# A change to a kernel

A Trainium2 kernel in raw Bass for eight cores. Each change is traced through the code before it is run; then its result is given, and at the end why.

## The inputs

From the reference program:

~~~python
kernel_name = 'mk_sandwich_d1_jaxref_r8_49f40a'
~~~

The reference program's inputs, by name, type and shape, before any split over the cores:

~~~text
L0_attn_x: float32 [8, 512, 128]
L0_attn_w_qkv: float32 [128, 6144]
L0_attn_w_out: float32 [1024, 128]
L0_ffn_router_W: float32 [128, 15]
L0_ffn_router_b: float32 [15]
L0_ffn_sW1: float32 [128, 128]
L0_ffn_sb1: float32 [128]
L0_ffn_sW2: float32 [128, 128]
L0_ffn_sb2: float32 [128]
L0_ffn_eW1: float32 [15, 128, 128]
L0_ffn_eb1: float32 [15, 128]
L0_ffn_eW2: float32 [15, 128, 128]
L0_ffn_eb2: float32 [15, 128]
~~~

## The kernel

This version passes the check below. Parts that the changes do not touch are left out, as marked.

~~~python
from contextlib import ExitStack
import concourse.bass as bass
from concourse import mybir
CORES = 8
P = 128
S, D = 512, 128
H = 8
NT = S // P
E = 15
EA = E + 1
EP = 16
TOPK = 3
# ... lines 13 to 18 left out
QKVS = dict(qu=0, ku=1, vu=2, q=3, k=4, v=5)
HALVES = [(0, NT // 2), (NT // 2, NT)]
# ... lines 21 to 29 left out
def runs_of(u):
    heads = [h for h, _ in UNITS[u]]
    return [(h, heads.index(h), heads.index(h) + heads.count(h)) for h in sorted(set(heads))]
# ... lines 33 to 100 left out
HALF_TILES = NT // 2
W1_PARTS = 4
def tile(t, to=None):
    return slice(t * P, (t + 1 if to is None else to) * P)
def castle_moe(nc, x, w_qkv, w_out, router_w, router_b, s_w1, s_b1, s_w2, s_b2, e_w1, e_b1, e_w2, e_b2, out):
    ALU, ACT, AX = mybir.AluOpType, mybir.ActivationFunctionType, mybir.AxisListType
    ctx = ExitStack()
    with ctx:
        def sb(name, shape, dt=F32):
            return ctx.enter_context(nc.sbuf_tensor(name, shape, dt))
        vu = sb("vu", [P, NT, H * D])
        hidden = vu[:, :, :].rearrange("p t n -> p (t n)").rearrange("p (e n) -> p e n", e=EA)
        vp_hi, vp_lo = sb("vp_hi", [P, NT - 1, H * D], F32R), sb("vp_lo", [P, NT - 1, H * D], F32R)
        MID_TILE, LAST_TILE = (hi - 1 for _, hi in HALVES)
# ... lines 115 to 145 left out
        wv_hi, wv_lo = sb("wv_hi", [P, H * D], F32R), sb("wv_lo", [P, H * D], F32R)
        wu_hi, wu_lo = sb("wu_hi", [P, H * D], F32R), sb("wu_lo", [P, H * D], F32R)
# ... lines 148 to 150 left out
        w_raw = dict(vu=work[:, 5 * 1024:6 * 1024], qu=work[:, 6 * 1024:7 * 1024], ku=vp_whole[MID_TILE][:, :],
                     q=vp_whole[LAST_TILE][:, :], k=w2_flat[:, 0:1024], v=w2_flat[:, 1024:2048])
        b1_raw, b1 = sb("b1_raw", [P, D]), sb("b1", [P, EA])
        b2 = sb("b2", [P, D])
        rw = sb("rw", [P, EP])
        rb = sb("rb", [P, E])
        ident, quarter = sb("ident", [P, P]), sb("quarter", [P, NT, P])
        x_in = sb("x_in", [P, NT, D])
        xn = sb("xn", [P, NT, D])
        x1n = xn
        xn_t, xn_hi, xn_lo = sb("xn_t", [P, S]), sb("xn_hi", [P, S], F32R), sb("xn_lo", [P, S], F32R)
        q_hi, q_lo, qu_t = sb("q_hi", [P, S], F32R), sb("q_lo", [P, S], F32R), sb("qu_t", [P, S])
        qu_hi, qu_lo = sb("qu_hi", [P, S], F32R), sb("qu_lo", [P, S], F32R)
        q_first = sb("q_first", [P, 2, P])
        neg_max, row_sum, row_inv = sb("neg_max", [P, NT]), sb("row_sum", [P, NT]), sb("row_inv", [P, NT])
        stats, mv = sb("stats", [P, NT, 6]), sb("mv", [P, NT, 2])
        var_eps, rstd, half_power = sb("var_eps", [P, NT]), sb("rstd", [P, NT]), sb("half_power", [P, NT])
        y_t, y_hi, y_lo = xn_t, qu_hi, qu_lo
        top, route_sum, route_inv = sb("top", [P, NT]), sb("route_sum", [P, NT]), sb("route_inv", [P, NT])
        N_MAX = 8
        logits, gates = sb("logits", [P, NT, E]), sb("gates", [P, NT, E + N_MAX - TOPK])
        top8, chosen, others = sb("top8", [P, NT, N_MAX]), sb("chosen", [P, NT, N_MAX]), sb("others", [P, NT, E + N_MAX - TOPK])
        cw, cw_t = qu_t[:, :].rearrange("p (t e) -> p t e", t=NT), sb("cw_t", [P, S])
        bank = [ctx.enter_context(nc.psum_tensor(f"bank{n}", [P, 512], F32)) for n in range(8)]
# ... lines 175 to 181 stand in the diff
        HID_BANK = [b_la, *b_rows]
        YE_BANK = [*b_pt, b_att]
        LAST_BANK = [b_u, b_q]
        b_tokens = [b_pt[1], b_q]
# ... lines 186 to 201 stand in the diff
            logits_made logits_shifted gates_exped route_step cw_ready
            cwt_made cwt_moved bias_made bias_moved hid_made hid_ready ye_made ye_added ye_weighed shared_added shared_joined ffn_normed ffn_centred result_ready tile_ready last_ye""".split()
        s = {n: ctx.enter_context(nc.semaphore(n)) for n in names + ["w_vu_right"] + ["w_" + n for n in QKVS]}
        def p_blocks(dst, src, u, slots):
            if len(slots) == 2 and len(runs_of(u)) == 2:
                at = p_place(u, slots[-1], 0) * P
                yield dst[:, at:at + 2 * P], src[:, 0:2 * P]
                return
            at = 0
            for c in sorted(slots):
                tiles, place = UNITS[u][c][1] + 1, p_place(u, c, 0)
                n = min(tiles, NT - 1)
                step = p_place(u, c, 1) - place
                first = min(place, P_TILES - step * n)
                blocks = dst[:, first * P:(first + step * n) * P].rearrange("p (j q) -> p j q", j=n)
                yield (blocks[:, :, (place - first) * P:(place - first + 1) * P],
                       src[:, at:at + n * P].rearrange("p (j q) -> p j q", j=n))
                at += tiles * P
        def by_head(queries, heads):
            return queries[:, :].rearrange("p (h n) -> p h n", h=heads)
        def of_heads(queries, c):
            return by_head(queries, 2)[:, :, tile(c)]
        def split_queries(u):
            heads = len(runs_of(u))
            return heads, S // heads - (P if first_slots(u) else 0)
        def row_place(u, n):
            c = rows_of(u)[n]
            w = (UNITS[u][c][1] + 1) * P
            at = n % 2 * S // 2 if short_rows(u) else 0
            return b_rows[n // 2 if short_rows(u) else n % 2][:, at:at + w]
        def p_bank(u, g):
            return (b_pt[0], b_pt[1], b_q, b_pt[0] if u == LAST else b_u)[g]
        block = ctx.enter_context(nc.Block())
        xv = x.rearrange("(t p) d -> p t d", p=P)
        ov = out.rearrange("(t p) d -> p t d", p=P)
        order = ["qu", "ku", "q", "k", "v"]
        products = [("mu", 0, 1), ("mq", 2, 3), ("wv", 4, None)]
# ... lines 239 to 245 stand in the diff
            at = QKVS["vu"] * 1024
            sp.dma_start(w_raw["vu"][:, columns(0)], w_qkv[:, at:at + 512]).then_inc(s["w_vu"], 16)
            sp.dma_start(w_raw["vu"][:, columns(1)], w_qkv[:, at + 512:at + 1024]).then_inc(s["w_vu_right"], 16)
            for n in order:
                sp.dma_start(w_raw[n], w_qkv[:, QKVS[n] * 1024:(QKVS[n] + 1) * 1024]).then_inc(s["w_" + n], 16)
            sp.dma_start(wo_raw[:, :, :], w_out.rearrange("(h p) n -> p h n", p=P)).then_inc(s["wo_loaded"], 16)
            sp.dma_start(w1_raw[:, 0:E, :], e_w1.rearrange("e d n -> d e n")).then_inc(s["ffn_loaded"], 16)
            sp.dma_start(w1_raw[:, E, :], s_w1).then_inc(s["ffn_loaded"], 16)
            sp.wait_ge(s["wt_made"], 2 * len(order))
            sp.dma_start(w2[:, 0:E, :], e_w2.rearrange("e d n -> d e n")).then_inc(s["ffn_loaded"], 16)
            sp.dma_start(w2[:, E, :], s_w2).then_inc(s["ffn_loaded"], 16)
            sp.wait_ge(s["pads_made"], 2)
            sp.dma_start(b1_raw[0:E, :], e_b1).then_inc(s["ffn_loaded"], 16)
            sp.dma_start(b1_raw[E:EA, :], s_b1.rearrange("(a n) -> a n", a=1)).then_inc(s["ffn_loaded"], 16)
            sp.dma_start(b2[0:E, :], e_b2).then_inc(s["ffn_loaded"], 16)
            sp.dma_start(b2[E:EA, :], s_b2.rearrange("(a n) -> a n", a=1)).then_inc(s["ffn_loaded"], 16)
            sp.dma_start(rw[:, 0:E], router_w).then_inc(s["ffn_loaded"], 16)
            sp.dma_start(rb[:, :], router_b.partition_broadcast(P)).then_inc(s["rb_loaded"], 16)
            lo, hi = HALVES[0]
            sp.wait_ge(s["result_ready"], 1)
            sp.dma_start(ov[:, lo:hi, :], result[:, lo:hi, :]).then_inc(s["stored"], 16)
            t = HALVES[1][0]
            sp.wait_ge(s["tile_ready"], 1)
            sp.dma_start(ov[:, t, :], result[:, t, :]).then_inc(s["stored"], 16)
            sp.wait_ge(s["stored"], 16 * 3)
        @block.gpsimd
        def _(pool):
# ... lines 273 to 310 left out
            def join_values(half):
                c = slice(half * 512, half * 512 + 512)
                pool.wait_ge(s["val_moved_v"], VALUES_V.index(8 + 2 * MID_TILE + half) + 1)
                g.tensor_tensor(vp_whole[MID_TILE][:, c], vp_hi[:, MID_TILE, c].bitcast(F32), vp_lo[:, MID_TILE, c].bitcast(F32), ALU.add)\
                    .then_inc(s["mid_made"], 1)
            def join_turned(n):
                t = tile(*HALVES[n])
                pool.wait_ge(s["ylo_made"], n + 1)
                g.tensor_tensor(y_t[:, t], y_hi[:, t].bitcast(F32), y_lo[:, t].bitcast(F32), ALU.add).then_inc(s["y_joined"], 1)
            def split_w1(part):
                pool.wait_ge(s["w1_hi_made"], part + 1)
                e = slice(part * EA // W1_PARTS, (part + 1) * EA // W1_PARTS)
                g.tensor_tensor(w1_lo[:, e, :], w1_raw[:, e, :], w1_hi[:, e, :].bitcast(F32), ALU.subtract)\
                    .then_inc(s["w1_lo_made"], 1)
            def add_shared(n, e):
                lo, hi = HALVES[n]
                k = SHARED_ORDER.index((n, e))
                pool.wait_ge(s["bias_moved"], n + 1)
                pool.wait_ge(s["ye_weighed"], HALF_TILES * (k + 1))
                if k:
                    pool.wait_ge(s["shared_added"], k)
                w = weighed[:, HALF_TILES * (k % 2):HALF_TILES * (k % 2 + 1), :]
                g.tensor_tensor(shared[:, lo:hi, :], shared[:, lo:hi, :], w, ALU.add).then_inc(s["shared_added"], 1)
            def make_result(n):
                lo, hi = HALVES[n]
                pool.wait_ge(s["rstd_made"], norms[0])
                for t in range(lo, hi):
                    last = g.tensor_scalar(normed[:, t, :], ffn[:, t, :], mv[:, t, 0:1], rstd[:, t:t + 1], ALU.subtract, ALU.mult)
# ... lines 339 to 354 stand in the diff
            for u in range(NU):
                unit(u)
                if u < 2:
                    join_values(u)
                elif u < 2 + W1_PARTS:
                    split_w1(u - 2)
                if u == 2:
                    pad_gates()
                if u == LAST:
                    join_turned(0)
            for stage, n, e in FFN_STEPS:
                if stage in ("att_stats", "x1_stats", "finish"):
                    inverse_root(*HALVES[n])
                elif stage == "x1_turned":
                    join_turned(n)
                elif stage == "result":
                    make_result(n)
                elif stage == "expert" and e in SHARED[n]:
                    add_shared(n, e)
        @block.tensor
        def _(pe):
            mm = nc.tensor.matmul
            def mm3(dst, a_hi, a_lo, c_hi, c_lo, start=True, stop=True, skip=False):
                mm(dst, a_lo, c_hi, start=start, stop=False, skip_group_check=skip)
                mm(dst, a_hi, c_lo, start=False, stop=False, skip_group_check=skip)
                return mm(dst, a_hi, c_hi, start=False, stop=stop, skip_group_check=skip)
            def value_group(k):
# ... lines 382 to 403 stand in the diff
                else:
                    pe.wait_ge(s["val_moved_a"], VALUES_A.index(k) + 1)
            def project(dst, hi_part, lo_part, u, made):
                for h, a, b in runs_of(u):
                    c, t = slice(h * D, (h + 1) * D), tile(UNITS[u][a][1], UNITS[u][b - 1][1] + 1)
                    last = mm3(dst[:, tile(a, b)], hi_part[:, c], lo_part[:, c], xn_hi[:, t], xn_lo[:, t])
                last.then_inc(s[made], 1)
            def project_u(u):
                project(b_u, mu_hi, mu_lo, u, "u_made")
            def project_q(u):
                project(b_q, mq_hi, mq_lo, u, "q_made")
            def lookahead_logits(u):
                pe.wait_ge(s["u_moved"], u + 1)
                if u:
                    pe.wait_ge(s["silu_made"], u)
                if len(runs_of(u)) == 1:
                    for c, (_, t) in enumerate(UNITS[u]):
                        last = mm(b_la[:, tile(c)], xn_t[:, tile(t)], qu_t[:, tile(c)], start=True, stop=True)
                else:
                    for c in range(HALF_TILES):
                        t = tile(UNITS[u][c][1])
                        last = mm3(of_heads(b_la, c), xn_hi[:, t], xn_lo[:, t], of_heads(qu_hi, c), of_heads(qu_lo, c))
                last.then_inc(s["quku_made"], 1)
            def lookahead_sum(u):
                pe.wait_ge(s["la_made"], u + 1)
                for c, (h, t) in enumerate(UNITS[u]):
                    last = mm(b_la[:, tile(c)], la_t[:, c, :], vu[:, t, h * D:(h + 1) * D], start=True, stop=True)
                last.then_inc(s["su_made"], 1)
            def score_row(u, n):
# ... lines 433 to 436 left out
                if c in first_slots(u):
                    last = mm(row_place(u, n), q_first[:, first_slots(u).index(c), :], xn_t[:, 0:w], start=True, stop=True)
                else:
                    last = mm3(row_place(u, n), q_hi[:, tile(c)], q_lo[:, tile(c)], xn_hi[:, 0:w], xn_lo[:, 0:w])
                last.then_inc(s["row_made"], 1)
            def transpose_rows(u, g):
                slots = groups_of(u)[g]
                pe.wait_ge(s["row_normed"], NT * u + rows_of(u).index(slots[-1]) + 1)
# ... lines 445 to 448 left out
                elif g == 3:
# ... lines 450 to 456 left out
            def attend(u, products):
                early, late = attends_of(u) if products else ([], [])
                for (h, a, b), j in products:
                    t = max(j, UNITS[u][a][1])
                    c0 = a + t - UNITS[u][a][1]
                    c, at = slice(h * D, (h + 1) * D), p_place(u, c0, j) * P
                    done = ((h, a, b), j) == late[-1] and u in HALF_DONE
                    if j == UNITS[u][b - 1][1]:
                        if j == MID_TILE:
                            pe.wait_ge(s["mid_made"], 2)
                        last = mm(b_att[:, tile(j)], vp_whole[j][:, c], p_last[u % 2][:, b // HALF_TILES - 1, :],
                                  start=False, stop=done, skip_group_check=True)
                    else:
                        last = mm3(b_att[:, tile(t, t + b - c0)], vp_hi[:, j, c], vp_lo[:, j, c],
# ... lines 471 to 474 left out
            def unit(u):
# ... lines 476 to 491 left out
                if u + 2 < NU:
                    project_u(u + 2)
# ... lines 494 to 507 left out
                if u == 0:
                    value_group(14)
                    value_group(15)
# ... lines 511 to 539 left out
            def router_logits(n):
                lo, hi = HALVES[n]
                pe.wait_ge(s["y_joined"], n + 1)
                for t in range(lo, hi):
                    last = mm(b_tail[n][:, t * EP:(t + 1) * EP], y_t[:, tile(t)], rw[:, :], start=True, stop=True)
# ... lines 545 to 552 left out
            def gate_bias(n):
                lo, hi = HALVES[n]
                pe.wait_ge(s["cwt_moved"], n + 1)
                pe.wait_ge(s["hid_ready"], HIDDEN_ORDER.index((n, E)) + 1)
                for t in range(lo, hi):
                    mm(b_tail[n][:, tile(t)], cw_t[:, tile(t)], b2[:, :], start=True, stop=False)
                    last = mm(b_tail[n][:, tile(t)], hidden[:, E, tile(t - lo)], w2[:, E, :], start=False, stop=True)
                last.then_inc(s["bias_made"], 1)
            def hidden_layer(n, e):
                lo, hi = HALVES[n]
                k, w = HIDDEN_ORDER.index((n, e)), (hi - lo) * P
                if e == E:
                    pe.wait_ge(s["ylo_made"], n + 1)
                    pe.wait_ge(s["w1_lo_made"], W1_PARTS)
# ... lines 567 to 570 left out
                mm3(HID_BANK[k % len(HID_BANK)][:, 0:w], w1_hi[:, e, :], w1_lo[:, e, :], y_hi[:, tile(lo, hi)], y_lo[:, tile(lo, hi)])\
                    .then_inc(s["hid_made"], 1)
            def output_layer(n, e):
                lo, hi = HALVES[n]
                k = EXPERT_ORDER.index((n, e))
                pe.wait_ge(s["hid_ready"], HIDDEN_ORDER.index((n, e)) + 1)
                if k >= len(YE_BANK):
                    before = EXPERT_ORDER[k - len(YE_BANK)]
                    if before in SHARED_ORDER:
                        pe.wait_ge(s["ye_weighed"], HALF_TILES * (SHARED_ORDER.index(before) + 1))
                    else:
                        pe.wait_ge(s["ye_added"], HALF_TILES * (OWN_ORDER.index(before) + 1))
                if (n, e) == EXPERT_ORDER[-1]:
                    pe.wait_ge(s["bias_moved"], len(HALVES))
                    for t, b in enumerate(LAST_BANK):
                        mm(b[:, tile(t)], hidden[:, e, tile(t)], w2[:, e, :], start=True, stop=True).then_inc(s["last_ye"], 1)
                    return
                for t in range(hi - lo):
                    last = mm(YE_BANK[k % len(YE_BANK)][:, tile(t)], hidden[:, e, tile(t)], w2[:, e, :], start=True, stop=True)
                last.then_inc(s["ye_made"], 1)
            def ffn_step(stage, n, e):
                if stage == "att_tokens":
                    att_tokens(n)
                elif stage == "x1_turned":
                    x1_turned(n)
                elif stage == "logits":
                    router_logits(n)
                elif stage == "gates_turned":
                    gates_turned(n)
                elif stage == "gate_bias":
                    gate_bias(n)
                elif stage == "hidden":
                    hidden_layer(n, e)
                elif stage == "expert":
                    output_layer(n, e)
            def turn_weights(k):
                m, half = k // 2, k % 2
# ... lines 608 to 613 stand in the diff
                last.then_inc(s["wt_made"], 1)
            def multiply_weights(k):
                _, left, right = products[k // 2]
                half = k % 2
                pe.wait_ge(s["wt_moved_v" if half else "wt_moved_a"], (left if right is None else right) + 1)
                if right is None:
                    pe.wait_ge(s["wo_loaded"], 16)
                if k < 2:
                    wait_values(VALUE_BANK.index(PRODUCT_BANK[k]))
                elif k < 4:
                    pe.wait_ge(s["prod_lo"], k - 1)
                for n in range(4):
                    h = half * 4 + n
                    rhs = wo_raw[:, h, :] if right is None else w_t[:, right, h * D:(h + 1) * D]
                    last = mm(bank[PRODUCT_BANK[k]][:, tile(n)], w_t[:, left, h * D:(h + 1) * D], rhs, start=True, stop=True)
                last.then_inc(s["prod_made"], 1)
            pe.wait_ge(s["zeros_made"], 1)
            def warm(n):
                for _ in range(n):
                    mm(b_att[:, 0:P], p_last[0][:, 0, :], p_last[0][:, 0, :], start=True, stop=True)
            warm(WARM_UP)
            pe.wait_ge(s["consts_made"], N_CONSTS)
            for n, (lo, hi) in enumerate(HALVES):
                warm(KEEP_WARM[n])
                pe.wait_ge(s["xn_ready"], n + 1)
                for t in range(lo, hi):
                    last = nc.tensor.transpose(XT_BANK[n][:, tile(t)], xn[:, t, :], ident[:, :])
                last.then_inc(s["xt_made"], 1)
# ... lines 642 to 672 stand in the diff
            lookahead_sum(0)
            project_u(1)
            for k in range(12, 14):
                value_group(k)
            pe.wait_ge(s["ffn_loaded"], 16 * 9)
            nc.tensor.transpose(b_pt[0][:, 0:P], b1_raw[:, :], ident[:, :]).then_inc(s["b1_made"], 1)
            for u in range(NU):
                unit(u)
            early, late = attends_of(NU - 1)
            pe.wait_ge(s["pt_moved"], GROUP0[NU] - 1)
            attend(NU - 1, early)
            for todo in LAST_UNIT_STEPS[-1]:
                ffn_step(*todo)
            pe.wait_ge(s["pt_moved"], GROUP0[NU])
            attend(NU - 1, late)
            for todo in FFN_STEPS:
                ffn_step(*todo)
        @block.scalar
        def _(act):
            a = nc.scalar.activation
            def move_values(k):
                act.wait_ge(s["val_made"], k + 1)
                t, half = value_place(k)
                c = columns(half)
                if k < 8:
                    a(vu[:, t, c], value_bank(k)[:, :], ACT.Copy).then_inc(s["val_moved_a"], 1)
                elif k < 14:
                    a(vp_hi[:, t, c], value_bank(k)[:, :], ACT.Copy).then_inc(s["val_hi"], 1)
                else:
                    a(vp_whole[LAST_TILE][:, c], value_bank(k)[:, :], ACT.Copy).then_inc(s["val_moved_a"], 1)
            def move_u(u):
                act.wait_ge(s["u_made"], u + 1)
                if len(runs_of(u)) == 1:
                    a(qu_t[:, :], b_u[:, :], ACT.Copy).then_inc(s["u_moved"], 1)
                else:
                    a(qu_hi[:, :], b_u[:, :], ACT.Copy).then_inc(s["uhi_made"], 1)
            def q_high(u):
                act.wait_ge(s["q_made"], u + 1)
                heads, split = split_queries(u)
                if split < S // heads:
                    a(q_first[:, 0:heads, :], by_head(b_q, heads)[:, :, 0:P], ACT.Copy)
                a(by_head(q_hi, heads)[:, :, S // heads - split:], by_head(b_q, heads)[:, :, S // heads - split:], ACT.Copy)\
                    .then_inc(s["qhi_made"], 1)
            def tanh_logits(u):
                act.wait_ge(s["quku_made"], u + 1)
                a(b_la[:, :], b_la[:, :], ACT.Tanh, scale=0.5).then_inc(s["tanh_la"], 1)
# ... lines 719 to 727 left out
            def p_high(u, g):
                act.wait_ge(s["pt_made"], GROUP0[u] + g + 1)
                tiles = sum(UNITS[u][c][1] + 1 for c in groups_of(u)[g])
                for c in groups_of(u)[g]:
                    if UNITS[u][c][1] == UNITS[u][-1][1]:
                        a(p_last[u % 2][:, (c + 1) // HALF_TILES - 1, :], p_bank(u, g)[:, tile(tiles - 1)], ACT.Copy)
                for dst, src in p_blocks(p_hi[u % 2], p_bank(u, g), u, groups_of(u)[g]):
                    last = a(dst, src, ACT.Copy)
                last.then_inc(s["pt_hi"], 1)
            def att_moved(n):
                t = tile(*HALVES[n])
                act.wait_ge(s["att_made"], n + 1)
                a(att_t[:, t], b_att[:, t], ACT.Copy).then_inc(s["att_moved"], 1)
            def y_high(n):
                t = tile(*HALVES[n])
                act.wait_ge(s["yt_made"], n + 1)
                a(y_hi[:, t], b_tail[n][:, t], ACT.Copy).then_inc(s["yhi_made"], 1)
            def unit(u):
                for n in range(NT):
                    exp_row(u, n)
                    if n == 0 and u + 1 < NU:
                        tanh_logits(u + 1)
                    if n == 1 and u + 2 < NU:
                        move_u(u + 2)
# ... lines 752 to 756 left out
                if u == 0:
                    move_values(15)
# ... lines 759 to 767 left out
            def w1_high(part):
                e = slice(part * EA // W1_PARTS, (part + 1) * EA // W1_PARTS)
                act.wait_ge(s["ffn_loaded"], 16 * 9)
                a(w1_hi[:, e, :], w1_raw[:, e, :], ACT.Copy).then_inc(s["w1_hi_made"], 1)
# ... lines 772 to 775 left out
            def move_gates(n):
                t = tile(*HALVES[n])
                act.wait_ge(s["cwt_made"], n + 1)
                a(cw_t[:, t], b_tail[n][:, t], ACT.Copy).then_inc(s["cwt_moved"], 1)
            def relu(n, e):
                lo, hi = HALVES[n]
                k, w = HIDDEN_ORDER.index((n, e)), (hi - lo) * P
                act.wait_ge(s["hid_made"], k + 1)
                a(hidden[:, e, 0:w], HID_BANK[k % len(HID_BANK)][:, 0:w], ACT.Relu, bias=b1[:, e:e + 1]).then_inc(s["hid_ready"], 1)
            def weigh_expert(n, e):
                lo, hi = HALVES[n]
                k, ye = SHARED_ORDER.index((n, e)), EXPERT_ORDER.index((n, e))
# ... lines 788 to 791 left out
                for t in range(lo, hi):
                    a(weighed[:, HALF_TILES * (k % 2) + t - lo, :], YE_BANK[ye % len(YE_BANK)][:, tile(t - lo)], ACT.Copy,
                      scale=cw[:, t, e:e + 1]).then_inc(s["ye_weighed"], 1)
            def move_bias(n):
                lo, hi = HALVES[n]
                act.wait_ge(s["bias_made"], n + 1)
                a(shared[:, lo:hi, :], b_tail[n][:, tile(lo, hi)].rearrange("p (t n) -> p t n", n=D), ACT.Copy).then_inc(s["bias_moved"], 1)
            def ffn_step(stage, n, e):
                if stage == "att_moved":
                    att_moved(n)
                elif stage == "x1_turned":
                    y_high(n)
                elif stage == "exp_gates":
                    exp_gates(n)
                elif stage == "gates_turned":
                    move_gates(n)
                elif stage == "hidden":
                    relu(n, e)
                elif stage == "gate_bias":
                    move_bias(n)
                elif stage == "expert" and e in SHARED[n]:
                    weigh_expert(n, e)
            def move_weights(k):
                act.wait_ge(s["wt_made"], k + 1)
                a(w_t[:, k // 2, 0:512], bank[4 + k % 4][:, :], ACT.Copy).then_inc(s["wt_moved_a"], 1)
            def product_high(k):
                act.wait_ge(s["prod_made"], k + 1)
                hi = prod_dst[products[k // 2][0]][0]
                a(hi[:, (k % 2) * 512:(k % 2) * 512 + 512], bank[PRODUCT_BANK[k]][:, :], ACT.Copy,
                  scale=1.0 if k >= 4 else SCALE).then_inc(s["prod_hi"], 1)
            def value_weights_high(half):
                act.wait_ge(s["w_vu_right" if half else "w_vu"], 16)
                a(wu_hi[:, columns(half)], w_raw["vu"][:, columns(half)], ACT.Copy).then_inc(s["wu_hi_made"], 1)
            def turned_high(n):
# ... lines 826 to 854 stand in the diff
            move_u(1)
            for k in range(12, 14):
                move_values(k)
            act.wait_ge(s["b1_made"], 1)
            a(b1[:, :], b_pt[0][:, 0:EA], ACT.Copy).then_inc(s["b1_moved"], 1)
            act.wait_ge(s["consts_made"], N_CONSTS)
            for u in range(NU):
                unit(u)
            for todo in LAST_UNIT_STEPS[-1] + FFN_STEPS:
                ffn_step(*todo)
            t = HALVES[1][1] - 1
            act.wait_ge(s["tile_ready"], HALF_TILES)
            act.dma_start(ov[:, t, :], result[:, t, :]).then_inc(s["stored"], 16)
        @block.vector
        def _(dve):
            v = nc.vector
            norms, summed, steps = [0], [0], [0]
            def row_sums(tiles, lo, hi, wait_tile=None):
                norms[0] += 1
                for t in range(lo, hi):
                    if wait_tile:
                        wait_tile(t)
                    v.bn_stats(stats[:, t, :], tiles(t)).then_inc(s["stats_made"], 1)
                    summed[0] += 1
            def row_variances(lo, hi):
# ... lines 880 to 884 left out
                v.tensor_scalar(var_eps[:, lo:hi], mv[:, lo:hi, 1], EPS, None, ALU.add).then_inc(s["var_made"], 1)
# ... lines 886 to 888 left out
            def normalise(dst, tiles, lo, hi, rooted=None):
                dve.wait_ge(s["rstd_made"], rooted or norms[0])
                for t in range(lo, hi):
                    last = v.tensor_scalar(dst[:, t, :], tiles(t), mv[:, t, 0:1], rstd[:, t:t + 1], ALU.subtract, ALU.mult)
# ... lines 893 to 895 left out
            def att_tile(t):
                return b_tokens[t // HALF_TILES][:, tile(t)]
# ... lines 898 to 901 left out
            def low_part(dst, src, hi):
                return v.tensor_tensor(dst, src, hi.bitcast(F32), ALU.subtract)
            def move_values(k):
                dve.wait_ge(s["val_made"], k + 1)
                t, half = value_place(k)
                c = columns(half)
                v.tensor_copy(vu[:, t, c] if k < 8 else vp_whole[LAST_TILE][:, c], value_bank(k)[:, :]).then_inc(s["val_moved_v"], 1)
            def value_low(k):
                dve.wait_ge(s["val_hi"], k - 7)
                t, half = value_place(k)
                c = columns(half)
                low_part(vp_lo[:, t, c], value_bank(k)[:, :], vp_hi[:, t, c]).then_inc(s["val_moved_v"], 1)
            def p_low(u, g):
                dve.wait_ge(s["pt_hi"], GROUP0[u] + g + 1)
                slots = groups_of(u)[g]
                for (dst, src), (hi, _) in zip(p_blocks(p_lo[u % 2], p_bank(u, g), u, slots), p_blocks(p_hi[u % 2], p_bank(u, g), u, slots)):
                    last = low_part(dst, src, hi)
                last.then_inc(s["pt_moved"], 1)
            def q_low(u):
                dve.wait_ge(s["qhi_made"], u + 1)
                heads, split = split_queries(u)
                low_part(*(by_head(q, heads)[:, :, S // heads - split:] for q in (q_lo, b_q, q_hi))).then_inc(s["qlo_made"], 1)
            def u_low(u):
                if len(runs_of(u)) == 2:
                    dve.wait_ge(s["uhi_made"], sum(len(runs_of(w)) == 2 for w in range(u + 1)))
                    low_part(qu_lo[:, :], b_u[:, :], qu_hi[:, :]).then_inc(s["u_moved"], 1)
            def lookahead(u):
                dve.wait_ge(s["tanh_la"], u + 1)
                v.scalar_tensor_tensor(la_t[:, :, :], b_la[:, :].rearrange("p (t q) -> p t q", q=P), 1.0,
                                       quarter[:, :, :], ALU.add, ALU.mult).then_inc(s["la_made"], 1)
            def silu(u):
                dve.wait_ge(s["tanh_made"], u + 1)
                v.scalar_tensor_tensor(diag[u % 2], tanh_su[:, :, :], 1.0, b_la[:, :].rearrange("p (t q) -> p t q", q=P),
                                       ALU.subtract, ALU.mult).then_inc(s["silu_made"], 1)
            def max_row(u, n):
# ... lines 937 to 939 left out
                v.tensor_tensor_reduce(out=probs(u, c), in0=row_place(u, n), in1=neg_silu[u % 2][:, c, S - w:S],
                                       scale=-1.0, scalar=BIG, op0=ALU.add, op1=ALU.min,
# ... lines 942 to 949 left out
            def att_normalise(n):
# ... lines 951 to 953 left out
                v.tensor_tensor(x1[:, lo:hi, :], normed[:, lo:hi, :], x_in[:, lo:hi, :], ALU.add).then_inc(s["x1_ready"], 1)
# ... lines 955 to 962 left out
            def y_low(n):
                t = tile(*HALVES[n])
                dve.wait_ge(s["yhi_made"], n + 1)
                low_part(y_lo[:, t], b_tail[n][:, t], y_hi[:, t]).then_inc(s["ylo_made"], 1)
            def unit(u):
# ... lines 968 to 983 left out
                else:
# ... lines 985 to 1000 left out
                    if u == 0:
                        move_values(14)
# ... lines 1003 to 1025 left out
            def shift_logits(n):
# ... lines 1027 to 1031 left out
                step(v.tensor_tensor(logits[:, lo:hi, :], raw, rb[:, :].unsqueeze(1).to_broadcast(wide), ALU.add))
# ... lines 1033 to 1035 left out
                v.tensor_tensor(logits[:, lo:hi, :], logits[:, lo:hi, :], top[:, lo:hi].unsqueeze(2).to_broadcast(wide),
                                ALU.subtract).then_inc(s["logits_shifted"], 1)
            def softmax_gates(n):
                lo, hi = HALVES[n]
                dve.wait_ge(s["gates_exped"], n + 1)
                step(v.tensor_reduce(route_sum[:, lo:hi], gates[:, lo:hi, 0:E], AX.X, ALU.add))
# ... lines 1042 to 1045 left out
            def top_gates(n):
# ... lines 1047 to 1058 left out
                v.tensor_tensor(cw[:, lo:hi, 0:E], gates[:, lo:hi, 0:E], others[:, lo:hi, 0:E], ALU.subtract).then_inc(s["cw_ready"], 1)
            def add_expert(n, e):
                lo, hi = HALVES[n]
                k, ye = OWN_ORDER.index((n, e)), EXPERT_ORDER.index((n, e))
# ... lines 1063 to 1068 left out
                for t in range(lo, hi):
# ... lines 1070 to 1075 left out
                    else:
# ... lines 1077 to 1080 left out
                        last = v.scalar_tensor_tensor(ffn[:, t, :], made, weight, ffn[:, t, :], ALU.mult, ALU.add)
                    last.then_inc(s["ye_added"], 1)
            def wait_added(n, t):
                dve.wait_ge(s["ye_added"], HALF_TILES * (done[0] - 1) + t - HALVES[n][0] + 1)
            def add_shared(n):
                dve.wait_ge(s["shared_added"], sum(len(experts) for experts in SHARED[:n + 1]))
                for t in range(*HALVES[n]):
                    wait_added(n, t)
                    v.tensor_tensor(ffn[:, t, :], shared[:, t, :], ffn[:, t, :], ALU.add).then_inc(s["shared_joined"], 1)
                joined.append((n, done[0]))
            def finish(n):
# ... lines 1092 to 1094 left out
                if n:
                    for t in range(lo, hi):
                        last = v.tensor_scalar(normed[:, t, :], ffn[:, t, :], mv[:, t, 0:1], None, ALU.subtract)
# ... lines 1098 to 1100 left out
                    for t in range(lo, hi):
                        v.scalar_tensor_tensor(result[:, t, :], normed[:, t, :], rstd[:, t:t + 1], x1[:, t, :], ALU.mult, ALU.add)\
                            .then_inc(s["tile_ready"], 1)
            joined, done = [], [0]
            def ffn_step(stage, n, e):
                if stage == "logits":
                    shift_logits(n)
                elif stage == "gates":
                    softmax_gates(n)
                elif stage == "top_gates":
                    top_gates(n)
                elif stage == "att_stats":
                    att_stats(n)
                elif stage == "att_normalise":
                    att_normalise(n)
                elif stage == "x1_stats":
                    x1_stats(n)
                elif stage == "x1_normalise":
                    x1_normalise(n)
                elif stage == "x1_turned":
                    y_low(n)
                elif stage == "expert" and e not in SHARED[n]:
                    add_expert(n, e)
                    done[0] += 1
                elif stage == "add_shared":
                    add_shared(n)
                elif stage == "finish":
                    finish(n)
            def move_weights(k):
                dve.wait_ge(s["wt_made"], k + 1)
                v.tensor_copy(w_t[:, k // 2, 512:1024], bank[4 + k % 4][:, :]).then_inc(s["wt_moved_v"], 1)
            def product_low(k):
                dve.wait_ge(s["prod_hi"], k + 1)
                hi, lo = prod_dst[products[k // 2][0]]
                c = slice((k % 2) * 512, (k % 2) * 512 + 512)
                v.scalar_tensor_tensor(lo[:, c], bank[PRODUCT_BANK[k]][:, :], 1.0 if k >= 4 else SCALE,
                                       hi[:, c].bitcast(F32), ALU.mult, ALU.subtract).then_inc(s["prod_lo"], 1)
            v.memset(p_last[0][:, 0, :], 0.0).then_inc(s["zeros_made"], 1)
            dve.wait_ge(s["x_loaded"], 16)
            for lo, hi in HALVES:
                row_stats(x_tile, lo, hi)
            for n, (lo, hi) in enumerate(HALVES):
                normalise(xn, x_tile, lo, hi, n + 1).then_inc(s["xn_ready"], 1)
            def turned_low(n):
                t = tile(*HALVES[n])
                dve.wait_ge(s["xhi_made"], n + 1)
# ... lines 1147 to 1171 stand in the diff
            dve.wait_ge(s["consts_made"], N_CONSTS)
            value_low(8)
            lookahead(0)
            for k in range(9, 11):
                value_low(k)
            dve.wait_ge(s["silu_zeroed"], 1)
            silu(0)
            for k in range(11, 13):
                value_low(k)
            for u in range(NU):
                unit(u)
            for todo in sum(LAST_UNIT_STEPS[len(groups_of(LAST)) - 1:], []) + FFN_STEPS:
                ffn_step(*todo)
INS = ["x", "w_qkv", "w_out", "router_W", "router_b", "sW1", "sb1", "sW2", "sb2", "eW1", "eb1", "eW2", "eb2"]
def kernel(**inputs):
    import numpy as np
    import concourse.bacc as bacc
    from concourse.bass_utils import run_bass_kernel_spmd
    nc = bacc.Bacc("TRN2", target_bir_lowering=False, num_devices=CORES)
    arrays, args = {}, []
    for n in INS:
        a = np.ascontiguousarray(inputs[("L0_attn_" if n in INS[:3] else "L0_ffn_") + n])
        arrays[f"in_{n}"] = a
# ... lines 1195 to 1200 left out
~~~

## The check

Each version is built for the chip and then run in the instruction-level simulator with its race detector on. The run must end, and the outputs must be finite and agree with the reference within bounds. A version can fail by a data race, a semaphore race, a deadlock, NaN or inf, wrong values, a read of memory that it has not written, or a refusal by the build. The simulator fills memory that was never written with NaN and refuses most reads of bytes that still belong to an earlier tile.

## Change 1, to the kernel above

~~~diff
--- before.py
+++ after.py
@@ -175,7 +175,8 @@
         b_att, b_q, b_u, b_la = bank[0], bank[1], bank[2], bank[3]
         b_rows, b_pt = bank[4:6], bank[6:8]
         N_VALUES = 16
-        VALUE_BANK = [0, 2, 3, 0, 1, 0, 1, 0, 7, 0, 4, 5, 1, 7, 6, 0]
+        VALUE_BANK = [0, 2, 3, 4, 1, 0, 7, 0, 7, 0, 4, 5, 1, 7, 6, 0]
+        N_PLAIN = HALF_TILES
         VALUES_V = [1, 3, 5, 7] + list(range(8, 15))
         VALUES_A = [0, 2, 4, 6, 15]
         XT_BANK = [b_q, b_pt[1]]
@@ -186,16 +187,14 @@
         b_tail = [b_u, b_q]
         def value_place(k):
             return (k % 4, k // 4) if k < 8 else (k % 8 // 2, k % 2)
-        def columns(half, part=None):
-            if part is None:
-                return slice(half * 512, half * 512 + 512)
-            return slice(half * 512 + part * 256, half * 512 + part * 256 + 256)
+        def columns(half):
+            return slice(half * 512, half * 512 + 512)
         def value_bank(k):
             return bank[VALUE_BANK[k]]
         names = """zeros_made pads_made cw_padded x_loaded wo_loaded ffn_loaded rb_loaded consts_made stored
-            wt_made wt_moved_a wt_moved_v prod_made prod_hi prod_lo wu_hi_made wu_lo_v wu_lo_p w1_hi_made w1_lo_made
+            wt_made wt_moved_a wt_moved_v prod_made prod_hi prod_lo wu_hi_made wu_lo_made w1_hi_made w1_lo_made
             mid_made silu_zeroed b1_made b1_moved
-            xn_ready xt_made xhi_made xlo_made xt_whole val_made val_hi val_moved_a val_moved_v
+            xn_ready xt_made xhi_made xlo_made xt_moved val_made val_hi val_moved_a val_moved_v
             q_made u_made qhi_made qlo_made u_moved uhi_made quku_made tanh_la la_made su_made tanh_made silu_made silu_masked
             row_made row_maxed row_exped inv_made row_normed pt_made pt_hi pt_moved att_made att_moved atok_made
             stats_made mv_made var_made rstd_made att_normed x1_ready x1n_ready yt_made yhi_made ylo_made y_joined
@@ -239,7 +238,7 @@
         PRODUCT_BANK = [2, 3, 2, 3, 6, 7]
         prod_dst = dict(mu=(mu_hi, mu_lo), mq=(mq_hi, mq_lo), wv=(wv_hi, wv_lo))
         N_CONSTS = 8
-        WARM_UP, KEEP_WARM = 9, (7, 3, 3)
+        WARM_UP, KEEP_WARM = 9, (3, 2, 1)
         @block.sync
         def _(sp):
             sp.dma_start(x_in[:, :, :], xv).then_inc(s["x_loaded"], 16)
@@ -339,16 +338,8 @@
                 last.then_inc(s["ffn_normed"], 1)
                 pool.wait_ge(s["ffn_normed"], 1)
                 g.tensor_tensor(result[:, lo:hi, :], normed[:, lo:hi, :], x1[:, lo:hi, :], ALU.add).then_inc(s["result_ready"], 1)
-            def value_weights_low(half):
-                c = columns(half, 1)
-                pool.wait_ge(s["wu_hi_made"], half + 1)
-                g.tensor_tensor(wu_lo[:, c], w_raw["vu"][:, c], wu_hi[:, c].bitcast(F32), ALU.subtract).then_inc(s["wu_lo_p"], 1)
             for lo, hi in HALVES:
                 inverse_root(lo, hi)
-            value_weights_low(0)
-            value_weights_low(1)
-            pool.wait_ge(s["xlo_made"], 2)
-            g.tensor_tensor(xn_t[:, :], xn_hi[:, :].bitcast(F32), xn_lo[:, :].bitcast(F32), ALU.add).then_inc(s["xt_whole"], 1)
             pool.wait_ge(s["prod_made"], 2 * len(products))
             g.memset(silu_zeros, 0.0).then_inc(s["silu_zeroed"], 1)
             mask_silu(0)
@@ -382,22 +373,40 @@
                 before = [n for n in range(k) if VALUE_BANK[n] == VALUE_BANK[k]]
                 if before:
                     wait_values(before[-1])
-                if k in (0, 2):
-                    pe.wait_ge(s["xlo_made"], k // 2 + 1)
-                if k in (0, 4):
-                    pe.wait_ge(s["wu_lo_v"], k // 4 + 1)
-                    pe.wait_ge(s["wu_lo_p"], k // 4 + 1)
                 if k == 8:
                     pe.wait_ge(s["prod_lo"], 2 * len(products))
                 if k == 12:
                     pe.wait_ge(s["qlo_made"], 1)
                 if k == 14:
                     pe.wait_ge(s["b1_moved"], 1)
-                hi, lo = ((wu_hi, wu_lo), (wv_hi, wv_lo))[k // 8]
                 t, half = value_place(k)
                 c = columns(half)
-                mm3(value_bank(k)[:, :], xn_hi[:, tile(t)], xn_lo[:, tile(t)], hi[:, c], lo[:, c])\
-                    .then_inc(s["val_made"], 1)
+                if k < N_PLAIN:
+                    pe.wait_ge(s["xt_moved"], 1)
+                    pe.wait_ge(s["w_vu"], 16)
+                    mm(value_bank(k)[:, :], xn_t[:, tile(t)], w_raw["vu"][:, c], start=True, stop=True).then_inc(s["val_made"], 1)
+                elif k < 8:
+                    value_high(k)
+                    value_rest(k)
+                else:
+                    mm3(value_bank(k)[:, :], xn_hi[:, tile(t)], xn_lo[:, tile(t)], wv_hi[:, c], wv_lo[:, c])\
+                        .then_inc(s["val_made"], 1)
+            def value_high(k):
+                t, half = value_place(k)
+                c = columns(half)
+                pe.wait_ge(s["xhi_made"], len(HALVES))
+                if value_bank(k) is XT_BANK[0]:
+                    pe.wait_ge(s["xlo_made"], 1)
+                if value_bank(k) is XT_BANK[1]:
+                    pe.wait_ge(s["xt_moved"], 2)
+                pe.wait_ge(s["wu_hi_made"], half + 1)
+                mm(value_bank(k)[:, :], xn_hi[:, tile(t)], wu_hi[:, c], start=True, stop=False)
+                pe.wait_ge(s["xlo_made"], len(HALVES))
+                mm(value_bank(k)[:, :], xn_lo[:, tile(t)], wu_hi[:, c], start=False, stop=False)
+            def value_rest(k):
+                t, half = value_place(k)
+                pe.wait_ge(s["wu_lo_made"], half + 1)
+                mm(value_bank(k)[:, :], xn_hi[:, tile(t)], wu_lo[:, columns(half)], start=False, stop=True).then_inc(s["val_made"], 1)
             def wait_values(k):
                 if k in VALUES_V:
                     pe.wait_ge(s["val_moved_v"], VALUES_V.index(k) + 1)
@@ -608,6 +617,8 @@
                 pe.wait_ge(s["w_" + order[m]], 16)
                 if k >= 4:
                     pe.wait_ge(s["wt_moved_a" if k % 2 == 0 else "wt_moved_v"], (k - 4) // 2 + 1)
+                elif 4 + k in VALUE_BANK[:8]:
+                    wait_values(VALUE_BANK.index(4 + k))
                 for n in range(4):
                     c = (half * 4 + n) * D
                     last = nc.tensor.transpose(bank[4 + k % 4][:, tile(n)], w_raw[order[m]][:, c:c + D], ident[:, :])
@@ -642,31 +653,33 @@
             warm(KEEP_WARM[2])
             for k in range(4):
                 value_group(k)
+            value_high(4)
+            wait_values(0)
+            value_high(5)
+            value_rest(4)
+            value_rest(5)
+            value_group(6)
             for k in range(4):
                 turn_weights(k)
-            value_group(4)
+            value_group(7)
             multiply_weights(0)
-            value_group(5)
             multiply_weights(1)
             for k in range(4, 8):
                 turn_weights(k)
-            value_group(6)
             multiply_weights(2)
             multiply_weights(3)
-            turn_weights(8)
-            turn_weights(9)
-            value_group(7)
+            for k in range(8, 10):
+                turn_weights(k)
+            pe.wait_ge(s["prod_lo"], 3)
+            project_u(0)
             multiply_weights(4)
             multiply_weights(5)
-            pe.wait_ge(s["prod_lo"], 3)
-            project_u(0)
-            wait_values(6)
+            wait_values(4)
             pe.wait_ge(s["prod_lo"], 4)
             project_q(0)
-            value_group(8)
-            pe.wait_ge(s["xt_whole"], 1)
+            pe.wait_ge(s["xt_moved"], len(HALVES))
             lookahead_logits(0)
-            for k in range(9, 12):
+            for k in range(8, 12):
                 value_group(k)
             wait_values(6)
             wait_values(7)
@@ -826,29 +839,36 @@
                 t = tile(*HALVES[n])
                 act.wait_ge(s["xt_made"], n + 1)
                 a(xn_hi[:, t], XT_BANK[n][:, t], ACT.Copy).then_inc(s["xhi_made"], 1)
-            value_weights_high(0)
+            def turned_whole(n):
+                t = tile(*HALVES[n])
+                act.wait_ge(s["xt_made"], n + 1)
+                if n:
+                    act.wait_ge(s["xlo_made"], n + 1)
+                a(xn_t[:, t], XT_BANK[n][:, t], ACT.Copy).then_inc(s["xt_moved"], 1)
+            turned_whole(0)
             turned_high(0)
             turned_high(1)
+            value_weights_high(0)
+            move_values(0)
+            turned_whole(1)
             value_weights_high(1)
-            move_values(0)
-            move_values(2)
+            for k in range(2, 8, 2):
+                move_values(k)
             move_weights(0)
             move_weights(2)
-            move_values(4)
             product_high(0)
             product_high(1)
             move_weights(4)
             move_weights(6)
-            move_values(6)
             product_high(2)
             product_high(3)
             move_weights(8)
+            move_u(0)
             product_high(4)
             product_high(5)
-            move_u(0)
             q_high(0)
+            tanh_logits(0)
             move_values(8)
-            tanh_logits(0)
             for k in range(9, 12):
                 move_values(k)
             tanh_sums(0)
@@ -1147,25 +1167,25 @@
                 low_part(xn_lo[:, t], XT_BANK[n][:, t], xn_hi[:, t]).then_inc(s["xlo_made"], 1)
             def value_weights_low(half):
                 dve.wait_ge(s["wu_hi_made"], half + 1)
-                c = columns(half, 0)
-                low_part(wu_lo[:, c], w_raw["vu"][:, c], wu_hi[:, c]).then_inc(s["wu_lo_v"], 1)
-            value_weights_low(0)
+                c = columns(half)
+                low_part(wu_lo[:, c], w_raw["vu"][:, c], wu_hi[:, c]).then_inc(s["wu_lo_made"], 1)
             turned_low(0)
             turned_low(1)
+            value_weights_low(0)
+            move_values(1)
             value_weights_low(1)
-            move_values(1)
             move_values(3)
+            move_values(5)
             move_weights(1)
             move_weights(3)
+            move_values(7)
             product_low(0)
-            move_values(5)
             product_low(1)
             move_weights(5)
             move_weights(7)
             product_low(2)
             product_low(3)
             move_weights(9)
-            move_values(7)
             product_low(4)
             product_low(5)
             q_low(0)
~~~

### Trace

1. Hunks, in order.
- `VALUE_BANK` becomes `[0,2,3,4,1,0,7,0 | 7,0,4,5,1,7,6,0]`; `N_PLAIN = HALF_TILES` = 2.
- `columns` loses `part`. Semaphores `wu_lo_v`, `wu_lo_p`, `xt_whole` go; `wu_lo_made`, `xt_moved` come.
- `KEEP_WARM` becomes (3, 2, 1).
- Pool loses its share of `wu_lo` and its write of `xn_t`.
- `value_group`: k = 0, 1 become one fp32 matmul from `xn_t` and `w_raw["vu"]`; k = 2..7 split into `value_high` and `value_rest`.
- `turn_weights` gains a wait for k < 4.
- The PE, ACT and DVE prologues are reordered; ACT gains `turned_whole`; DVE forms all of `wu_lo`.

2. Plain values. k = 0, 1 have place (0,0), (1,0), so they read `xn_t` columns 0..255 and `w_raw["vu"][:, 0:512]`. `turned_whole(0)` writes `xn_t[:, 0:256]` and gives the first `xt_moved`; the DMA of the left half gives `w_vu` 16. PE waits for both. Is the operand legal? Both are fp32 SBUF operands, and the output is 512 fp32, one PSUM bank, which the Trainium skill's PSUM page allows. Banks 0 and 2 are free: only `warm` wrote bank 0, on PE itself. Closed.

3. Who reads the transposes? `XT_BANK` is bank 1 for half 0 and bank 7 for half 1. ACT runs `turned_whole(0)`, `turned_high(0)` on bank 1, then `turned_high(1)` on bank 7. DVE's `turned_low(0)` waits `xhi_made` 1, after both ACT reads of bank 1. `turned_low(1)` waits 2. `turned_whole(1)` waits `xlo_made` 2, so ACT's second read of bank 7 follows DVE's. This matters because the Trainium skill's PSUM page says that even two readers on one bank and quadrant collide. No pair overlaps here.

4. When may PE overwrite banks 1 and 7? Value 4 goes to bank 1: `value_high(4)` waits `xhi_made` 2 and `xlo_made` 1, and `xt_moved` 1 was waited for at k = 0. All three readers of bank 1 are covered. The `is` tests hold because `value_bank` returns the same list objects. Value 6 goes to bank 7 and waits `xt_moved` 2, which follows `xlo_made` 2. Closed.

5. Values 2 and 3: banks 3 and 4, new to use. The first matmul needs `xhi_made` 2 and `wu_hi_made` 1, the second `xlo_made` 2, the third `wu_lo_made` 1. The groups for 4 and 5 are open together, but in banks 1 and 0, so `start=True` on bank 0 cannot clear bank 1's bits. `value_high` has no earlier-use wait of its own: value 5 shares bank 0 with value 0, and `wait_values(0)` (`val_moved_a` 1) stands before it; bank 1 has no earlier value. For half 1, `wu_hi_made` 2 and `wu_lo_made` 2 cover columns 512..1023. Every `wu_lo` column is now written by DVE under `columns(half)`.

6. Count order. `val_made` rises for 0, 1, 2, 3, 4, 5, 6, 7 in that order, because `value_rest(4)` precedes `value_rest(5)`. ACT moves 0, then 2, 4, 6: this matches `VALUES_A`. DVE moves 1, 3, 5, 7, then 8 onward: this matches `VALUES_V`. Each semaphore has one incrementing engine here.

7. Early deadlock? ACT's `move_values(0)` needs `val_made` 1, which needs only `xt_moved` 1 and `w_vu`, both already reachable. Next `turned_whole(1)` needs `xlo_made` 2, and DVE issues that first. DVE's `value_weights_low(0)` needs ACT's `value_weights_high(0)`; `move_values(1)` needs `val_made` 2, both plain. `value_weights_low(1)` needs `wu_hi_made` 2, which ACT reaches after `turned_whole(1)`. PE's values 2, 3 need only `wu_lo_made` 1. `value_rest(4)` needs 2. No cycle.

8. Weight turns. k = 0 uses bank 4: `VALUE_BANK.index(4)` = 3, so `val_moved_v` 2. k = 1, 2 use banks 5, 6, not in the first eight entries. k = 3 uses bank 7: index 6, so `val_moved_a` 4; ACT does move 6 before `move_weights(0)`, and PE made value 6 already. k = 4..9 wait for the move four back: k = 4 `wt_moved_a` 1, k = 7 `wt_moved_v` 2, k = 9 `wt_moved_v` 3.

9. Value 7, bank 0: `before` is [0, 5], so `val_moved_v` 3. DVE then does move_weights 1, 3 and move 7; PE has issued turns 0..3 by then. Products 0 and 1 use banks 2, 3: `index(2)` = 1 gives `val_moved_v` 1, `index(3)` = 2 gives `val_moved_a` 2. Products 2, 3 wait `prod_lo` 1, 2. DVE's `product_low(0)` stands behind `move_values(7)`, needing `val_made` 8, which PE issues before product 0.

10. Is `project_u(0)` before products 4, 5 safe? It writes bank 2 after `prod_lo` 3, hence after ACT's and DVE's reads of product 2, and `mu_hi`, `mu_lo` are complete at 2. ACT's `move_u(0)` now precedes `product_high(4)`; PE issues `project_u(0)` before product 4, so the orders agree. DVE reaches `product_low(2)` before `move_weights(9)`. Product 4 waits `wt_moved_a` 5, so turn 6 has left bank 6; product 5 waits `wt_moved_v` 5, so turn 7 has left bank 7.

11. `project_q(0)` writes bank 1, now last held by value 4: `wait_values(4)` is `val_moved_a` 3. `lookahead_logits(0)` writes bank 3 after `prod_lo` 4 and reads `xn_t` after `xt_moved` 2. ACT's `tanh_logits(0)` now precedes `move_values(8)`, and PE likewise issues the logits before value 8. DVE's `value_low(8)` then `lookahead(0)` follow without a cycle.

12. Values 8..13. k = 8, bank 7: value 6 moved, and `prod_lo` 6 frees product 5. k = 9, bank 0: value 7. k = 10, bank 4: value 3, and turn 8 left by `wt_moved_a` 5. k = 11, bank 5: turn 9 left by `wt_moved_v` 5. k = 12, bank 1: value 4 and `qlo_made`. k = 13, bank 7: value 8. All closed.

13. Removed Pool work. Its `silu_zeros` memset may touch `work`, where `w_raw["vu"]` lives; the aliasing line is left out. It still waits `prod_made` 6. By then PE has finished its plain reads, and its `wu_lo_made` 2 wait covers DVE's reads and, through `wu_hi_made` 2, ACT's. `join_turned` rewrites `xn_t` only after `ylo_made`, far later. No printed line names a removed semaphore or passes `part` to `columns`.

14. `xn_t` was hi + lo and is now a direct fp32 copy of the transpose: the same value or nearer. The plain fp32 product lacks nothing that the three-term product had. No fault was found. The riskiest access is value 6 over the transpose in bank 7, closed by `pe.wait_ge(s["xt_moved"], 2)` behind ACT's `xlo_made` wait. The forecast is a pass.

Verdict before the run: it passes the check (chance of passing: 92 in 100).

### Result

The version passed the check. It also gave the right result on a Trainium2 chip.

## Why change 1 passed

A near version failed with a data race:

~~~text
PsumBankConflict: PSUM bank conflict (core 0): Activation READ(bank7) and the earlier DVE READ(bank7) both use PSUM bank 7, partitions 0-31, and nothing orders them: the earlier instruction is DVE instruction #17 and engine Activation is only synchronized with DVE instructions through #15.
Prior Instruction I-1706 : DVE TensorTensor wait:S[xhi_made]>=2 out=[dt.float32r@xn_lo_set+256:[[512, 128], [1, 256]]] in=[dt.float32@bank7_set+256:[[512, 128], [1, 256]], dt.float32@xn_hi_set+256:[[512, 128], [1, 256]]] op=AluOpType.subtract  update:S[xlo_made]++1
[cut]
~~~

From that version to this one:

~~~diff
--- before.py
+++ after.py
@@ -843,4 +843,6 @@
                 t = tile(*HALVES[n])
                 act.wait_ge(s["xt_made"], n + 1)
+                if n:
+                    act.wait_ge(s["xlo_made"], n + 1)
                 a(xn_t[:, t], XT_BANK[n][:, t], ACT.Copy).then_inc(s["xt_moved"], 1)
             turned_whole(0)
~~~

The change gives ACT a second read of the transposed input, `a(xn_t[:, t], XT_BANK[n][:, t], ACT.Copy)`. Before it, ACT read each transpose bank once, in `turned_high`, and Pool formed `xn_t` from `xn_hi` and `xn_lo` in SBUF, so ACT had no second read of the bank to order against DVE's read in `turned_low`.

For half 0 the order comes from the queue. ACT issues `turned_whole(0)` before `turned_high(0)`, and DVE's `turned_low(0)` waits for the `xhi_made` that the latter gives.

For half 1 it does not. `turned_whole(1)` comes after `turned_high(1)`, whose `xhi_made` 2 lets DVE read bank 7 in `turned_low(1)`. Only `act.wait_ge(s["xlo_made"], n + 1)` under `if n:` holds ACT back.

The near version lacked that wait. Its message names this pair: DVE's subtract, released by `xhi_made>=2`, reading `bank7` into `xn_lo` at +256, against an Activation read of bank 7; ACT was synchronized with DVE only through #15, and the read is #17.

The deciding rule is in the Trainium skill's PSUM page, and the message agrees: two engines on one bank and quadrant conflict, two reads included. This version also gave the right result on a chip; the near version has no chip run shown.

The trace in hindsight. Step 3 decided it: it found the order for both halves and quoted the read-against-read rule that the near version broke. Steps 4 and 8 to 12 recount correctly: value 6 has no earlier value in bank 7 and waits `xt_moved` 2, turn 3 waits `val_moved_a` 4, value 7 waits `val_moved_v` 3. Step 14 named value 6's overwrite of bank 7 as the riskiest access; the near run failed on ACT's own second read of that bank, which the `xlo_made` wait cited in the same step holds back. Step 13 left the `work` aliasing to unprinted lines but ordered the reads anyway, and the pass agrees.

To carry over. When a change adds a read of a PSUM bank that another engine also reads, check for each call whether a semaphore, with queue order behind it, separates it from the other engine's read, because a read against a read on one bank and quadrant is also a conflict.
